# A change to a kernel

A Trainium2 kernel in raw Bass. Each change is traced through the code before it is run; then its result is given, and at the end why.

## The inputs

From the reference program:

~~~python
kernel_name = 'mk_gnn_resnorm_d4_gnn_r16_69f51c'
~~~

The reference program's inputs, by name, type and shape:

~~~text
x: float32 [6250, 128]
src: int32 [206250]
dst: int32 [206250]
edge_attr_16: float32 [206250, 16]
L0_gnn_W: float32 [128, 128]
L0_gnn_edge_w: float32 [16, 128]
L0_gnn_b: float32 [128]
L1_gnn_W_l: float32 [128, 128]
L1_gnn_b_l: float32 [128]
L1_gnn_W_r: float32 [128, 128]
L2_gnn_weight: float32 [128, 128]
L2_gnn_bias: float32 [128]
L3_gnn_gcn_w: float32 [128, 128]
L3_gnn_gcn_b: float32 [128]
L3_gnn_lin_w: float32 [128, 128]
L3_gnn_lin_b: float32 [128]
L3_gnn_gate_w: float32 [128, 128]
L3_gnn_gate_b: float32 [128]
L3_gnn_bn_gamma: float32 [128]
L3_gnn_bn_beta: float32 [128]
~~~

## The kernel

This version passes the check below. Parts that the changes do not touch are left out, as marked.

~~~python
from contextlib import ExitStack
import concourse.bass as bass
from concourse import mybir
F32 = mybir.dt.float32
F16 = mybir.dt.float16
I32 = mybir.dt.int32
ALU = mybir.AluOpType
ACT = mybir.ActivationFunctionType
AX = mybir.AxisListType
N = 6250
E = 206250
D = 128
ED = 16
P = 128
NB = -(-N // P)
NP = NB * P
T8 = 8
SN = 32
# ... lines 19 to 41 left out
BT = 7
NT = NB // BT
CH = 16
CN = CH * SN
NPAIR = NP // (2 * CN)
TAIL = NP - 2 * NPAIR * CN
SCALE = 1024.0
LAST = N - (NB - 1) * P
NCH = 2 * NPAIR + 1
XT_CUT = NT // 2 + 1
CB = CN // P
# ... lines 53 to 55 left out
NCK = NA // CHJ
# ... lines 57 to 62 left out
REDO_ROWS = 3 + 3 * NT
NJOB = NH - 2
(W_L0, W_L1, W_R1, W_L2, W_GCN, W_LIN, W_GATE) = range(7)
(B_L0, B_L1, B_L2, B_GCN, B_LIN, B_GATE, BN_GAMMA, BN_BETA) = range(8)
def in_loop_jobs():
    folds, turns, lins, sums = {}, {}, {}, {}
    done = [0] * NCK
    ready, to_turn, to_lin = [], [], []
# ... lines 71 to 92 left out
FOLDS, TURNS_X, LINS, SUMS, DONE = in_loop_jobs()
LAST_JOBS = [(NCK - 1, b, min(JB, LB - b)) for b in range(DONE[NCK - 1], LB, JB)] + [(NCK - 1, LB, NL)]
# ... lines 95 to 103 left out
def build(nc, xT_d, x_d, ea_d, src_d, dst_d, next_d, edges_d, firstq_d, first16_d, half_d, w_d, vec_d, out_d):
    ctx = ExitStack()
    with ctx:
        def sb(name, shape, dt=F32):
            return ctx.enter_context(nc.sbuf_tensor(name, shape, dt))
# ... lines 109 to 119 left out
        ones = sb("ones", [P, P])
        ident16 = sb("ident16", [P, P], F16)
        wts = sb("wts", [P, 7, D])
        vecs = sb("vecs", [P, 8, D])
# ... lines 124 to 164 left out
        first16_f = scratch[:, 2 * QN:2 * QN + NPB * FN].rearrange("p (b j) -> p b j", j=FN)
        at = [BIG[:, 0:CH * NB * SN], BIG[:, CH * NB * SN:]]
        yT = sb("yT", [P, YW])
        parts = yT[:, 0:NP].bitcast(F16).rearrange("p (b s f) -> p s b f", s=2, f=D)
        tmp = sb("tmp", [P, 5, BT * D])
        stage = tmp[:, 0:4, :].rearrange("p a b -> p (a b)")[:, 0:NB * SN].bitcast(F16).rearrange("p (h n) -> p h n", h=2)
        flat = tmp[:, :, :].rearrange("p a b -> p (a b)")
        xn = [tmp[:, k, :].rearrange("p (b f) -> p b f", f=D) for k in (0, 1)]
# ... lines 173 to 179 stand in the diff
        xn_l = flat[:, 0:NL * D].rearrange("p (b f) -> p b f", f=D)
        xnT_l = flat[:, NL * D:2 * NL * D]
        prep = flat[:, 4 * BT * D:4 * BT * D + 7 * P].rearrange("p (k e) -> p k e", e=P)
        hi_i = prep[:, 0, :].bitcast(I32)
        lo_key = prep[:, 1:3, :]
        key_raw, key_up = prep[:, 3, :], prep[:, 3, :]
        unused = prep[:, 4:7, :]
        g_deg = sb("g_deg", [P, 2, NB])
        fast_deg = sb("fast_deg", [P, 2, NB])
        small = sb("small", [P, 14, NB])
        deg, sdeg, scale_l1, src_l2, dst_l2, src_l3, dst_l3, self_l3 = (small[:, k, :] for k in range(8))
        roots = small[:, 8:11, :]
        on_l1, on_l2, on_l3 = (small[:, k, :] for k in range(11, 14))
        stats = sb("stats", [P, 2, BT, 6])
        mv_turn = sb("mv_turn", [P, 2, BT, 2])
        mean_var = sb("mean_var", [P, NB, 2])
        rstd = sb("rstd", [P, NB])
        shift = sb("shift", [P, NB])
# ... lines 198 to 203 stand in the diff
        before_16 = sb("before_16", [P, NPB])
        first_q = sb("first_q", [P, NPB], I32)
        first_edge = sb("first_edge", [P, NPB], I32)
        below = sb("below", [P, NPB, 3])
        pair_deg = sb("pair_deg", [P, NPB, 2])
        cols_key = sb("cols_key", [P, KW])
        cols_pf = sb("cols_pf", [P, P])
        cols = sb("cols", [P, P + KW], F16)
# ... lines 212 to 215 left out
        rows_d = nc.dram_tensor("rows", [NP, 2 * D], F16, kind="Internal").ap()
# ... lines 217 to 223 left out
        g_sum = at[1].bitcast(F32)[:, 0:NP]
        g_block = msg[:, 0, :]
        PB = ctx.enter_context(nc.psum_tensor("pb", [P, 8, 512], F32))
        s_in = {n: sem("in_" + n) for n in ("w", "edge_w", "xT0", "xT1", "vecs", "src", "edges", "firsts", "rows", "x")}
# ... lines 228 to 264 left out
        s_norm = sems("norm_", "sqrt recip ready")
        s_walk = {2: sems("walk2_", "xn0 xn1 xs0 xs1 hi0 hi1 lo yb0 yb1"),
                  3: sems("walk3_", "xn0 xn1 xs0 xs1 hi0 hi1 lo tp0 tp1 xnT lin y st0 st1"),
                  4: sems("walk4_", "xn0 xn1 st0 st1")}
        S = sems("dense_", "at0 at1 main0 main1 evac0 evac1 lin0 lin1 y0 y1 stats0 stats1")
        s_deg = sems("deg_", "pairs col root")
        s_gated = sems("gated_", "z0 z1 zt0 zt1 zts0 zts1 gate0 gate1 g0 g1 mix0 mix1")
        s_off = sem("fast_path_off_known")
        s_g = [sems("general0_", "in gathered0 place ew msg hot mm sum used done")] + 3 * [
            sems("general_", "table in gathered1 gathered2 gathered3 place msg hot mm sum used block lin done")]
        s_bn = sem("bn_dve")
        s_bn_pe = sem("bn_pe")
        s_bn_act = sem("bn_act")
        s_bn_pool = sem("bn_pool")
        s_x3 = sem("x3_back")
        block = ctx.enter_context(nc.Block())
        LAST_BANK = [0] + [(1, 4, 5)[i % 3] for i in range(NCK - 1)]
        def needs(q):
            return (min(CB * q + CB, NB) * P - 1) // CD + 1 if (min(CB * q + CB, NB) * P - 1) // CD < NCK - 1 else NCK - 1
# ... lines 284 to 291 left out
        def walk(eng, fn):
            with eng.Fori(0, NT // 2) as p:
                for s in range(2):
                    fn(2 * p + s, s, p)
            if NT % 2:
                fn(NT - 1, 0, NT // 2)
        def walk_ahead(eng, ahead, fn):
            assert NT % 2
            ahead(0, 0, 0)
            with eng.Fori(0, NT // 2) as p:
# ... lines 302 to 305 left out
            fn(NT - 1, 0, NT // 2)
        def of(k, c, p):
            return (k - 2) * (NPAIR + 1 - c) + p
        def job_bank(n):
            return PB[:, 2 + (n + 1) % 2, WIN:WIN + CD]
        def group(a, g):
            return a[:, GB * g:GB * g + GB, :]
        def piece_of(r, size):
            return ring[r][:, 0:CHJ * size * SN].rearrange("p (h n) -> p h n", h=CHJ)
        def blocks(a, t):
            return a[:, bass.ds(t * BT, BT), :]
        def chunks(eng, fn):
            with eng.Fori(0, NPAIR) as p:
# ... lines 319 to 325 stand in the diff
        def off(eng):
            eng.wait_ge(s_off, 12)
            return eng.value_load(off_i[0:1, 0:1], min_val=0, max_val=1)
        def general_sync(sp, k, g_off):
            g = s_g[k]
            before = max(k - 1, 0)
            with sp.If(g_off > 0):
                if k == 0:
                    sp.wait_ge(s_pe, NH + 1)
                    sp.wait_ge(s_msg, 2 * NH)
                else:
                    if k == 1:
                        sp.wait_ge(s_redo["dve"], REDO_ROWS + 5 * NT)
                    else:
                        sp.wait_ge(s_walk[k]["lo"], NT)
                    for part_of in range(2):
                        sp.dma_start(rows_d[:, part_of * D:part_of * D + D].rearrange("(b p) f -> p b f", p=P), parts_v[part_of]).then_inc(g["table"], 16)
                with sp.Fori(0, NH) as n:
                    sp.wait_ge(g["used"], before * NH + n)
                    sp.dma_start(g_src[:, :], src_d[:, bass.ds(n * T8, T8)]).then_inc(g["in"], 16)
                    sp.dma_start(g_dst[:, :], dst_d[:, bass.ds(n * T8, T8)]).then_inc(g["in"], 16)
                    if k == 0:
                        sp.dma_start(ea[:, 0, :], ea_d[bass.ds(n, 1), :, :].rearrange("o p n -> (o p) n")).then_inc(g["in"], 16)
                sp.wait_ge(g["done"], before + 1)
        def general_pool(pool, k, g_off):
            g = s_g[k]
            before = max(k - 1, 0)
            with pool.If(g_off > 0):
                if k > 0:
                    pool.wait_ge(g["table"], 32 * (before + 1))
                with pool.Fori(0, NH) as n:
                    pool.wait_ge(g["in"], before * NH * loads(k) + n * loads(k) + loads(k))
                    pool.sem_inc(s_seen, 1)
                    for t in range(T8):
                        nc.gpsimd.indirect_dma_start(g_rows[k][:, t, :], None, rows_d if k > 0 else xw_d,
                                                     bass.IndirectOffsetOnAxis(ap=g_src[:, t:t + 1], axis=0)).then_inc(g[f"gathered{k}"], 16)
        def loads(k):
            return 48 if k == 0 else 32
        def general_pe(pe, k, g_off):
            g = s_g[k]
            before = max(k - 1, 0)
            with pe.If(g_off > 0):
# ... lines 368 to 392 left out
                if k > 0:
                    with pe.Fori(0, NB) as b:
                        pe.wait_ge(g["block"], before * NB + b + 1)
                        pe.wait_ge(g["lin"], before * NB + b)
                        nc.tensor.matmul(PB[:, 4, 0:D], g_block, wts[:, WGT[k], :], start=True, stop=True).then_inc(g["mm"], 1)
                pe.wait_ge(g["done"], before + 1)
        def general_dve(v, k, g_off):
            g = s_g[k]
            before = max(k - 1, 0)
            with v.If(g_off > 0):
# ... lines 403 to 405 left out
                else:
                    if k == 1:
                        v.wait_ge(s_redo["dve"], REDO_ROWS + 5 * NT)
                    if k == 2:
                        for s in range(2):
                            v.wait_ge(s_walk[k][f"yb{s}"], TURNS[s])
                    if k == 3:
                        v.wait_ge(s_walk[k]["y"], 2 * NT)
                    nc.vector.memset(g_sum, 0.0)
                with v.Fori(0, NH) as n:
# ... lines 416 to 419 left out
                    nc.vector.tensor_scalar(g_pad[:, :], g_place[:, 0, :], float(N), float(4 * NP), ALU.is_ge, ALU.mult).then_inc(g["place"], 1)
                    v.wait_ge(g["place"], before * NH * (NB + 3) + n * (NB + 3) + 2)
                    nc.vector.tensor_tensor(g_place[:, 1, :], g_place[:, 1, :], g_pad[:, :], ALU.add).then_inc(g["place"], 1)
                    if k == 0:
                        v.wait_ge(g["ew"], n + 1)
                        v.wait_ge(g[f"gathered{k}"], n * (16 * T8) + 16 * T8)
                        for q in range(2):
                            nc.vector.tensor_tensor(msg[:, 4 * q:4 * q + 4, :], PB[:, q, :].rearrange("p (t f) -> p t f", f=D), g_rows[0][:, 4 * q:4 * q + 4, :], ALU.mult).then_inc(g["msg"], 1)
                    with v.Fori(0, NB) as b:
# ... lines 429 to 432 left out
                        else:
                            nc.vector.tensor_tensor(g_hot_src, cols_pf[:, :].unsqueeze(1).broadcast_to([P, T8, P]), g_place[:, 1, :].unsqueeze(2).broadcast_to([P, T8, P]), ALU.is_equal).then_inc(g["hot"], 1)
                        v.wait_ge(g["mm"], before * (NH + 1) * NB + n * NB + b + 1)
                        nc.vector.tensor_scalar(g_place[:, :, :], g_place[:, :, :], float(-P), None, ALU.add).then_inc(g["place"], 1)
                        v.wait_ge(g["sum"], before * NH * NB + n * NB + b)
                        if k == 0:
                            nc.vector.tensor_tensor(x[:, bass.ds(b, 1), :], x[:, bass.ds(b, 1), :], PB[:, 2:3, 0:D], ALU.add)
                            nc.vector.tensor_tensor(g_deg[:, :, bass.ds(b, 1)], g_deg[:, :, bass.ds(b, 1)], PB[:, 3, 0:2].unsqueeze(2), ALU.add).then_inc(g["sum"], 1)
                        else:
                            nc.vector.tensor_tensor(g_sum[:, bass.ds(b * P, P)], g_sum[:, bass.ds(b * P, P)], PB[:, 2, 0:P], ALU.add).then_inc(g["sum"], 1)
# ... lines 443 to 446 left out
                if k > 0:
                    with v.Fori(0, NB) as b:
                        v.wait_ge(g["mm"], before * (NH + 1) * NB + NH * NB + b)
                        nc.vector.tensor_copy(g_block, g_sum[:, bass.ds(b * P, P)]).then_inc(g["block"], 1)
                        v.wait_ge(g["mm"], before * (NH + 1) * NB + NH * NB + b + 1)
                        nc.vector.scalar_tensor_tensor(out=Y_OF[k][:, bass.ds(b, 1), :].rearrange("p o f -> p (o f)"), in0=PB[:, 4, 0:D], scalar=DST_SCALE[k][:, bass.ds(b, 1)],
                                                       in1=Y_OF[k][:, bass.ds(b, 1), :].rearrange("p o f -> p (o f)"), op0=ALU.mult, op1=ALU.add).then_inc(g["lin"], 1)
                    v.wait_ge(g["lin"], (before + 1) * NB)
                v.sem_inc(g["done"], 1)
        @block.sync
        def _(sp):
# ... lines 458 to 464 left out
            sp.dma_start(half_i, half_d.broadcast_to([P, NH])).then_inc(s_in["edges"], 16)
# ... lines 466 to 476 left out
            sp.dma_start(next_i, next_d).then_inc(s_in["rows"], 16)
# ... lines 478 to 490 left out
            with nc.allow_non_contiguous_dma(reason="6400 counts, once"):
                sp.dma_start(deg_d.rearrange("(b p a) -> p b a", p=P, a=2), pair_deg[:, :, :]).then_inc(s_degst, 16)
                sp.wait_ge(s_degst, 16)
                sp.dma_start(fast_deg[:, 1, :], deg_d[0:NP].rearrange("(b p) -> p b", p=P)).then_inc(s_degin, 16)
# ... lines 495 to 504 left out
            with sp.If(g_off > 0):
                sp.wait_ge(s_redo["dve"], 1)
                sp.dma_start(x[:, 0:NB - 1, :], x_d[0:(NB - 1) * P, :].rearrange("(b p) f -> p b f", p=P)).then_inc(s_redo["x"], 16)
                sp.dma_start(x[0:LAST, NB - 1, :], x_d[(NB - 1) * P:N, :]).then_inc(s_redo["x"], 16)
            general_sync(sp, 0, g_off)
            general_sync(sp, 1, g_off)
            for k in (2, 3):
                general_sync(sp, k, g_off)
                def load(p, cs, nb):
                    for c in cs:
                        sp.wait_ge(S[f"main{c}"], of(k, c, p))
                        nh = nb * P // SN
                        sp.dma_start(at_d_of(c, nh), at_d[bass.ds(2 * CH * p + CH * c, nh), :, :].rearrange("h p n -> p h n")).then_inc(S[f"at{c}"], 16)
# ... lines 518 to 520 left out
            for c in range(2):
                sp.wait_ge(S[f"main{c}"], of(4, c, 0))
                sp.wait_ge(s_walk[3][f"st{c}"], 16 * TURNS[c])
            sp.dma_start(x3b, x3_d.rearrange("(b p) f -> p b f", p=P)).then_inc(s_x3, 16)
            Wk = s_walk[4]
            def store(t, s, p):
                sp.wait_ge(Wk[f"xn{s}"], p + 1)
                if p is NT // 2 and s == 0:
                    sp.dma_start(out_d[t * BT * P:(NB - 1) * P, :].rearrange("(b p) f -> p b f", p=P), xn[s][:, 0:BT - 1, :]).then_inc(Wk[f"st{s}"], 16)
                    sp.dma_start(out_d[(NB - 1) * P:N, :], xn[s][0:LAST, BT - 1, :]).then_inc(Wk[f"st{s}"], 16)
                else:
                    sp.dma_start(out_d[bass.ds(t * (BT * P), BT * P), :].rearrange("(b p) f -> p b f", p=P), xn[s]).then_inc(Wk[f"st{s}"], 16)
            walk(sp, store)
            sp.wait_ge(Wk["st0"], 16 * (NT // 2 + 2 * (NT % 2)))
            sp.wait_ge(Wk["st1"], 16 * TURNS[1])
        @block.gpsimd
        def _(pool):
# ... lines 538 to 551 left out
            nc.gpsimd.memset(eps_ln[:, 3:4], 0.0)
            nc.gpsimd.iota(valid[:, :], [[0, 1]], base=0, channel_multiplier=1, allow_small_or_imprecise_dtypes=True).then_inc(s_const, 1)
            for b in range(NPB):
# ... lines 555 to 557 left out
                nc.gpsimd.indirect_dma_start(first16_i[:, b, :], None, first16_d,
                                             bass.IndirectOffsetOnAxis(ap=first_q[:, b:b + 1], axis=0)).then_inc(s_f16, 16)
            def slots_in(b):
# ... lines 561 to 563 left out
                nc.gpsimd.indirect_dma_start(slots[:, b % 2, :, :].rearrange("p e k -> p (e k)"), None, edges_d,
                                             bass.IndirectOffsetOnAxis(ap=first_edge[:, b:b + 1], axis=0)).then_inc(s_slot[b % 2], 16)
            pool.wait_ge(s_tab, 5)
            pool.wait_ge(s_rowxw, 2 * NT)
# ... lines 568 to 573 left out
            for n in range(NH):
# ... lines 575 to 577 left out
                for t in range(n * T8, min(n * T8 + T8, ET)):
                    nc.gpsimd.indirect_dma_start(gath[:, T8 * (n % NG) + t % T8, :], None, xw_d,
                                                 bass.IndirectOffsetOnAxis(ap=src_i[:, t:t + 1], axis=0)).then_inc(s_gath[n % NG], 16)
# ... lines 581 to 584 left out
            general_pool(pool, 1, g_off)
            for k, bias in ((2, B_L2), (3, None)):
                Wk = s_walk[k]
                def residual(t, s, p):
                    pool.wait_ge(Wk[f"xn{s}"], p + 1)
                    if k < 3:
                        nc.gpsimd.tensor_tensor(blocks(y, t), xn[s], vecs[:, bias, :].unsqueeze(1).broadcast_to([P, BT, D]), ALU.add).then_inc(Wk[f"yb{s}"], 1)
                    else:
# ... lines 593 to 600 stand in the diff
            nc.vector.tensor_copy(firstq_f, firstq_i).then_inc(s_tab, 1)
            v.wait_ge(s_const, 1)
            v.wait_ge(s_tab, 1)
            for b in range(NPB):
                if b >= 4:
                    v.wait_ge(s_cut, b - 3)
                last = nc.vector.tensor_scalar(less[:, b % 4 * QN:b % 4 * QN + QN - 1], firstq_f[:, 1:QN], pair_dst[:, b:b + 1], None, ALU.is_lt, ALU.add, accum_out=before_q[:, b:b + 1]).then_inc(s_cut, 1)
                if b % 5 == 4:
                    v.wait_ge(s_cut, b + 1)
                    nc.vector.tensor_scalar(first_q[:, b - 4:b + 1], before_q[:, b - 4:b + 1], float(FN), None, ALU.mult).then_inc(s_q, 1)
            v.wait_ge(s_in["w"], 32)
            nc.vector.tensor_copy(yT[:, :], bias_l0[:, 0:1].broadcast_to([P, YW]))
            v.wait_ge(s_in["edges"], 48)
            nc.vector.tensor_tensor(rel[:, :].rearrange("p (n t) -> p n t", t=T8), dst_i.rearrange("p (n t) -> p n t", t=T8),
                                    half_i.unsqueeze(2).broadcast_to([P, NH, T8]), ALU.subtract).then_inc(s_tab, 1)
            v.wait_ge(s_f16, 16 * NPB)
            nc.vector.tensor_tensor(first16_f[:, :, 1:FN], first16_i[:, :, 1:FN], pair_dst[:, :].unsqueeze(2).broadcast_to([P, NPB, FN - 1]), ALU.is_lt).then_inc(s_tab, 1)
            v.wait_ge(s_tab, 3)
            nc.vector.tensor_reduce(out=before_16[:, :], in_=first16_f[:, :, 1:FN], axis=AX.X, op=ALU.add).then_inc(s_tab, 1)
            v.wait_ge(s_tab, 4)
            nc.vector.scalar_tensor_tensor(out=before_16[:, :], in0=before_q[:, :], scalar=float(FN), in1=before_16[:, :], op0=ALU.mult, op1=ALU.add).then_inc(s_cut, 1)
            v.wait_ge(s_cut, NPB + 1)
            nc.vector.tensor_scalar(first_edge[:, :], before_16[:, :], float(2 * FE), None, ALU.mult).then_inc(s_tab, 1)
# ... lines 624 to 628 left out
            def window_hot(n):
                at_tile = T8 * (n % 2)
                nc.vector.tensor_tensor(hot_win[:, at_tile:at_tile + T8, :], cols_pf[:, 0:WIN].unsqueeze(1).broadcast_to([P, T8, WIN]),
                                        rel[:, n * T8:n * T8 + T8].unsqueeze(2).broadcast_to([P, T8, WIN]), ALU.is_equal).then_inc(s_hotw, 1)
            cuts = [NPB + 1]
            def cut_step(instruction):
                instruction.then_inc(s_cut, 1)
                cuts[0] += 1
            def split_slots(b):
# ... lines 638 to 648 left out
                nc.vector.tensor_scalar(lo_key[:, 1, :], key_up, float(KW), None, ALU.min).then_inc(s_prep, 1)
# ... lines 650 to 653 left out
            def hots(j):
# ... lines 655 to 661 left out
                nc.vector.tensor_tensor(hot_key[:, at_pair:at_pair + NPR, :], cols[:, P:P + KW].unsqueeze(1).broadcast_to([P, NPR, KW]),
                                        lokeyT[:, b % 3, P + c:P + c + NPR].unsqueeze(2).broadcast_to([P, NPR, KW]), ALU.is_equal).then_inc(s_hot, 1)
# ... lines 664 to 672 left out
            def job_out(m):
                bank = job_bank(m)
                if m in FOLDS:
                    g = FOLDS[m]
                    if g == 0:
                        v.wait_ge(s_in["x"], 32)
                        v.wait_ge(s_in["vecs"], 16)
# ... lines 680 to 682 left out
                elif m in LINS:
                    g = LINS[m]
                    nc.vector.tensor_tensor(group(x, g), bank[:, 0:GB * P].rearrange("p (b f) -> p b f", f=D), vecs[:, B_L1, :].unsqueeze(1).broadcast_to([P, GB, D]), ALU.add).then_inc(s_jev, 1)
# ... lines 686 to 693 left out
            def fold_shift(n):
                if n - 5 in FOLDS:
# ... lines 696 to 698 left out
                    nc.vector.scalar_tensor_tensor(out=shift[:, at_g], in0=mean_var[:, at_g, 0], scalar=-1.0, in1=rstd[:, at_g], op0=ALU.mult, op1=ALU.mult).then_inc(s_frs, 1)
            def fold_stats(n):
# ... lines 701 to 714 left out
                if n - 4 in FOLDS:
                    g = FOLDS[n - 4]
                    v.wait_ge(s_fsq, g + 1)
                    nc.vector.reciprocal(rstd[:, GB * g:GB * g + GB], rstd[:, GB * g:GB * g + GB]).then_inc(s_frs, 1)
                if n - 6 in FOLDS:
                    g = FOLDS[n - 6]
                    v.wait_ge(s_fhi, g + 1)
                    nc.vector.scalar_tensor_tensor(out=group(parts_v[1], g), in0=xn_g, scalar=SCALE, in1=group(parts_v[0], g), op0=ALU.mult, op1=ALU.subtract).then_inc(s_part, 1)
            window_hot(0)
            for n in range(NH):
                v.wait_ge(s_pe, n + 1)
                v.wait_ge(s_gath[n % NG], 16 * T8 * (n // NG) + 16 * min(T8, ET - n * T8))
                for q in range(2):
                    nc.vector.tensor_tensor(msg[:, T8 * (n % 2) + 4 * q:T8 * (n % 2) + 4 * q + 4, :], PB[:, q, :].rearrange("p (t f) -> p t f", f=D),
                                            gath[:, T8 * (n % NG) + 4 * q:T8 * (n % NG) + 4 * q + 4, :], ALU.mult).then_inc(s_msg, 1)
# ... lines 730 to 822 left out
            def y_out(q):
                nb = min(CB, NB - CB * q)
                v.wait_ge(s_ylin, q + 1)
                for b in range(nb):
                    row = x[:, CB * q + b, :]
                    last = nc.vector.scalar_tensor_tensor(out=row, in0=PB[:, 2 + q % 2, b * P:b * P + P], scalar=scale_l1[:, CB * q + b:CB * q + b + 1], in1=row, op0=ALU.mult, op1=ALU.add)
                last.then_inc(s_y, 1)
            def y_stats(q):
                nb = min(CB, NB - CB * q)
# ... lines 832 to 854 left out
            def redo_stats(done):
                for t in range(NT):
# ... lines 857 to 859 left out
                    v.wait_ge(s_redo["dve"], done + 2 * t + 1)
# ... lines 861 to 863 left out
                    v.wait_ge(s_redo["dve"], done + 2 * t + 2)
            def norm(k):
                v.wait_ge(s_norm["sqrt"], k - 1)
                nc.vector.reciprocal(rstd[:, :], rstd[:, :]).then_inc(s_norm["recip"], 1)
                v.wait_ge(s_norm["recip"], k - 1)
                nc.vector.scalar_tensor_tensor(out=shift[:, :], in0=mean_var[:, :, 0], scalar=-1.0, in1=rstd[:, :], op0=ALU.mult, op1=ALU.mult).then_inc(s_norm["ready"], 1)
            g_off = off(v)
            v.wait_ge(s_yst, 2 * NCH)
            with v.If(g_off > 0):
                nc.vector.memset(x[:, NB - 1, :], 0.0).then_inc(s_redo["dve"], 1)
                v.wait_ge(s_redo["x"], 32)
                for t in range(NT):
                    nc.vector.tensor_tensor(blocks(x, t), blocks(x, t), vecs[:, B_L0, :].unsqueeze(1).broadcast_to([P, BT, D]), ALU.add).then_inc(s_redo["dve"], 1)
                v.wait_ge(s_redo["dve"], 1 + NT)
            general_dve(v, 0, g_off)
            with v.If(g_off > 0):
                redo_stats(1 + NT)
                v.wait_ge(s_redo["act"], 1)
                nc.vector.reciprocal(rstd[:, :], rstd[:, :]).then_inc(s_redo["dve"], 1)
                v.wait_ge(s_redo["dve"], REDO_ROWS - 1)
                nc.vector.scalar_tensor_tensor(out=shift[:, :], in0=mean_var[:, :, 0], scalar=-1.0, in1=rstd[:, :], op0=ALU.mult, op1=ALU.mult).then_inc(s_redo["dve"], 1)
                for t in range(NT):
                    at_t = REDO_ROWS + 5 * t
                    v.wait_ge(s_redo["act"], 2 + 2 * t)
                    nc.vector.tensor_scalar(xs[0], xn[0], SCALE, None, ALU.mult).then_inc(s_redo["dve"], 1)
# ... lines 889 to 893 left out
                    nc.vector.tensor_tensor(blocks(parts_v[1], t), xs[0], blocks(parts_v[0], t), ALU.subtract).then_inc(s_redo["dve"], 1)
# ... lines 895 to 898 left out
                    v.wait_ge(s_redo["dve"], at_t + 4)
                    nc.vector.tensor_tensor(blocks(x, t), blocks(x, t), vecs[:, B_L1, :].unsqueeze(1).broadcast_to([P, BT, D]), ALU.add).then_inc(s_redo["dve"], 1)
# ... lines 901 to 904 left out
            for k in (2, 3):
                norm(k)
                Wk = s_walk[k]
                def scaled(t, s, p):
# ... lines 909 to 912 left out
                    nc.vector.tensor_tensor(xs[s], xn[s], SRC_SCALE[k][:, bass.ds(t * BT, BT)].unsqueeze(2).broadcast_to([P, BT, D]), ALU.mult).then_inc(Wk[f"xs{s}"], 1)
                def split(t, s, p):
# ... lines 915 to 921 left out
                    nc.vector.tensor_tensor(blocks(parts_v[1], t), xs[s], blocks(parts_v[0], t), ALU.subtract).then_inc(Wk["lo"], 1)
# ... lines 923 to 933 left out
                def dense(p, cs, nb):
                    at_block = [CB * (2 * p + c) for c in range(2)]
                    for c in cs:
                        v.wait_ge(S[f"lin{c}"], of(k, c, p + 1))
                        if k == 3:
                            v.wait_ge(s_gated[f"zt{c}"], p)
                            v.wait_ge(s_gated[f"mix{c}"], 5 * p)
                        for b in range(nb):
                            row = y[:, bass.ds(at_block[c] + b, 1), :].rearrange("p o f -> p (o f)")
                            last = nc.vector.scalar_tensor_tensor(out=zpre[c][:, b * P:b * P + P] if k == 3 else row, in0=PB[:, 4 + c, b * P:b * P + P],
                                                                  scalar=ON_SCALE[k][:, bass.ds(at_block[c] + b, 1)], in1=row, op0=ALU.mult, op1=ALU.add)
                        last.then_inc(S[f"y{c}"], 1)
                    if k == 3:
                        for c in cs:
                            n = nb * P
                            v.wait_ge(s_gated[f"gate{c}"], p + 1)
                            nc.vector.tensor_tensor(gate[c][:, 0:n].rearrange("p (b f) -> p b f", f=D), PB[:, 6 + c, 0:n].rearrange("p (b f) -> p b f", f=D),
                                                    vecs[:, B_GATE, :].unsqueeze(1).broadcast_to([P, nb, D]), ALU.add).then_inc(s_gated[f"mix{c}"], 1)
                    for c in cs:
                        if k < 3:
                            v.wait_ge(S[f"y{c}"], of(k, c, p + 1))
                            v.sem_inc(s_seen, 1)
                            for b in range(nb):
                                last = nc.vector.bn_stats(stats[:, c, b, :], y[:, bass.ds(at_block[c] + b, 1), :].rearrange("p o f -> p (o f)"))
                            last.then_inc(S[f"stats{c}"], 1)
                            v.wait_ge(S[f"stats{c}"], 3 * of(k, c, p) + 1)
                            v.sem_inc(s_seen, 1)
                            for b in range(nb):
                                last = nc.vector.bn_aggr(mv_turn[:, c, b, :], stats[:, c, b, :])
                            last.then_inc(S[f"stats{c}"], 1)
                            v.wait_ge(S[f"stats{c}"], 3 * of(k, c, p) + 2)
                            nc.vector.tensor_copy(mean_var[:, bass.ds(at_block[c], nb), :], mv_turn[:, c, 0:nb, :]).then_inc(S[f"stats{c}"], 1)
                        else:
                            n = nb * P
                            xl = x[:, bass.ds(at_block[c], nb), :].rearrange("p b f -> p (b f)")
                            v.wait_ge(s_gated[f"z{c}"], p + 1)
                            v.wait_ge(s_gated[f"zt{c}"], p + 1)
                            nc.vector.tensor_tensor(zpre[c][:, 0:n], zpre[c][:, 0:n], xl, ALU.subtract).then_inc(s_gated[f"mix{c}"], 1)
                            v.wait_ge(s_gated[f"mix{c}"], 5 * p + 2)
                            v.wait_ge(s_gated[f"g{c}"], p + 1)
                            nc.vector.tensor_tensor(zpre[c][:, 0:n], zpre[c][:, 0:n], gate[c][:, 0:n], ALU.mult).then_inc(s_gated[f"mix{c}"], 1)
                            v.wait_ge(s_gated[f"mix{c}"], 5 * p + 3)
                            nc.vector.tensor_tensor(zpre[c][:, 0:n], zpre[c][:, 0:n], xl, ALU.add).then_inc(s_gated[f"mix{c}"], 1)
                            v.wait_ge(s_gated[f"mix{c}"], 5 * p + 4)
                            nc.vector.tensor_scalar(xl, zpre[c][:, 0:n], 0.0, None, ALU.max).then_inc(s_gated[f"mix{c}"], 1)
                chunks(v, dense)
            step = [0]
# ... lines 981 to 1020 stand in the diff
            for t in range(NT):
                if t in (0, XT_CUT):
                    pe.wait_ge(s_in[f"xT{int(t > 0)}"], 16)
                for b in range(BT):
                    if b % 4 == 0 and t >= 2:
                        pe.wait_ge(s_rowev, 2 * (t - 2) + b // 4 + 1)
                    last = nc.tensor.matmul(PB[:, 2 * (t % 2) + b // 4, b % 4 * P:b % 4 * P + P], xT[:, (t * BT + b) * P:(t * BT + b + 1) * P], wts[:, W_L0, :], start=True, stop=True)
                    if b in (3, BT - 1):
# ... lines 1029 to 1046 left out
            def job(n):
# ... lines 1048 to 1055 left out
                elif n in TURNS_X:
# ... lines 1057 to 1059 left out
                elif n in LINS:
# ... lines 1061 to 1064 left out
                elif n in SUMS:
                    c, b0, size = SUMS[n]
                    i = JOB_AT[n]
                    pe.wait_ge(s_part, -(-(b0 + size) // GB))
# ... lines 1069 to 1090 left out
            pe.wait_ge(s_rowev, 2 * NT)
# ... lines 1092 to 1123 left out
            nc.tensor.matmul(PB[:, 7, 0:3 + NG1], ones[:, :], flags[:, :], start=True, stop=True).then_inc(s_off, 1)
            def last_piece(at_job):
                c, b0, size = LAST_JOBS[at_job]
# ... lines 1127 to 1130 left out
                pe.wait_ge(s_part, NG1 + int(b0 + size > LB))
# ... lines 1132 to 1140 left out
            def y_linear(q):
                nb = min(CB, NB - CB * q)
# ... lines 1143 to 1178 left out
            with pe.If(g_off > 0):
# ... lines 1180 to 1188 left out
                pe.wait_ge(s_redo["dve"], REDO_ROWS + 5 * NT)
            general_pe(pe, 1, g_off)
            pe.wait_ge(s_y, NCH)
            for k in (2, 3):
# ... lines 1193 to 1207 left out
                if k == 3:
                    walk_ahead(pe, turned, linear)
                    pe.wait_ge(Wk["lo"], NT)
                    pe.wait_ge(Wk["y"], 2 * NT)
                general_pe(pe, k, g_off)
                def dense(p, cs, nb, late=None):
                    n = nb * P
                    for c in cs:
                        pe.wait_ge(S[f"at{c}"], 16 * of(k, c, p + 1))
                        pe.wait_ge(S[f"evac{c}"], of(k, c, p))
                        if late and c == 0 and len(cs) == 1:
                            turned_z(*late)
                        for b in range(NB):
                            if late and c == len(cs) - 1 and b == NB // 4:
# ... lines 1222 to 1228 left out
                        if late and c == 0 and len(cs) == 2:
                            turned_z(*late)
                    for c in cs:
                        pe.wait_ge(S[f"evac{c}"], of(k, c, p + 1))
                        pe.wait_ge(S[f"y{c}"], of(k, c, p))
                        for b in range(nb):
                            last = nc.tensor.matmul(PB[:, 4 + c, b * P:b * P + P], aggT[c][:, b * P:b * P + P], wts[:, WGT[k], :], start=True, stop=True)
                        last.then_inc(S[f"lin{c}"], 1)
                def turned_z(p, cs, nb):
                    for c in cs:
                        pe.wait_ge(s_gated[f"z{c}"], p + 1)
                        pe.wait_ge(s_gated[f"zts{c}"], p)
                        for b in range(nb):
                            last = nc.tensor.transpose(PB[:, 2 + c, b * P:b * P + P], zpre[c][:, b * P:b * P + P], ident[:, :])
                        last.then_inc(s_gated[f"zt{c}"], 1)
                def gate_products(p, cs, nb):
                    for c in cs:
                        pe.wait_ge(s_gated[f"g{c}"], p)
                        pe.wait_ge(s_gated[f"zts{c}"], p + 1)
                        for b in range(nb):
                            last = nc.tensor.matmul(PB[:, 6 + c, b * P:b * P + P], zT[c][:, b * P:b * P + P], wts[:, W_GATE, :], start=True, stop=True)
                        last.then_inc(s_gated[f"gate{c}"], 1)
                if k < 3:
                    chunks(pe, dense)
                else:
                    dense(0, (0, 1), CB, late=None)
                    with pe.Fori(1, NPAIR) as p:
                        dense(p, (0, 1), CB, late=(p - 1, (0, 1), CB))
# ... lines 1257 to 1266 stand in the diff
                for q, nb in ((0, 4), (1, BT - 4)):
                    act.wait_ge(s_rowxw, 2 * t + q + 1)
                    if t >= 2 and q == 0:
                        act.wait_ge(s_rowst[t % 2], 16 * (t // 2))
                    nc.scalar.copy(xwS[:, T8 * (t % 2) + 4 * q:T8 * (t % 2) + 4 * q + nb, :], PB[:, 2 * (t % 2) + q, 0:nb * P].rearrange("p (b n) -> p b n", n=P)).then_inc(s_rowev, 1)
            act.wait_ge(s_const, 2)
            act.dma_start(x[:, 0:NB - 1, :], x_d[0:(NB - 1) * P, :].rearrange("(b p) f -> p b f", p=P)).then_inc(s_in["x"], 16)
            act.dma_start(x[0:LAST, NB - 1, :], x_d[(NB - 1) * P:N, :]).then_inc(s_in["x"], 16)
            act.dma_start(vecs[:, :, :], vec_d.broadcast_to([P, 8, D])).then_inc(s_in["vecs"], 16)
# ... lines 1276 to 1287 left out
            for n in range(NH):
# ... lines 1289 to 1302 left out
                if n - 4 in FOLDS:
                    g = FOLDS[n - 4]
                    act.wait_ge(s_fst, 2 * g + 2)
                    nc.scalar.activation(rstd[:, GB * g:GB * g + GB], mean_var[:, GB * g:GB * g + GB, 1], ACT.Sqrt, bias=eps_ln[:, 1:2]).then_inc(s_fsq, 1)
                if n - 5 in FOLDS:
# ... lines 1308 to 1312 left out
                    for b in range(GB):
                        last = nc.scalar.activation(xn_g[:, b, :], x[:, GB * g + b, :], ACT.Identity, scale=rstd[:, GB * g + b:GB * g + b + 1], bias=shift[:, GB * g + b:GB * g + b + 1])
# ... lines 1315 to 1320 left out
            nc.scalar.activation(rstd[:, LB:NB], mean_var[:, LB:NB, 1], ACT.Sqrt, bias=eps_ln[:, 1:2]).then_inc(s_lact, 1)
            act.wait_ge(s_lx, 5)
            for b in range(NL):
                last = nc.scalar.activation(xn_l[:, b, :], x[:, LB + b, :], ACT.Identity, scale=rstd[:, LB + b:LB + b + 1], bias=shift[:, LB + b:LB + b + 1])
            last.then_inc(s_lact, 1)
            act.wait_ge(s_lact, 2)
            nc.scalar.activation(parts_v[0][:, LB:NB, :], xn_l, ACT.Copy, scale=SCALE).then_inc(s_lact, 1)
            act.wait_ge(s_lpe, 2)
            nc.scalar.copy(xnT_l, PB[:, 3, 0:NL * P]).then_inc(s_lact, 1)
            act.wait_ge(s_deg["root"], 3)
            nc.scalar.activation(roots, roots, ACT.Sqrt).then_inc(s_deg["root"], 1)
# ... lines 1332 to 1339 stand in the diff
                nc.scalar.activation(rstd[:, :], mean_var[:, :, 1], ACT.Sqrt, bias=eps_ln[:, 1:2]).then_inc(s_norm["sqrt"], 1)
            def rows(k, t, s, p):
                Wk = s_walk[k]
                for n in {1: ("tp", "xs", "yb"), 2: ("xs", "yb"), 3: ("tp", "xs"), 4: ()}[k]:
                    act.wait_ge(Wk[f"{n}{s}"], p)
                if k >= 3:
                    act.wait_ge(Wk[f"st{s}"], 16 * p)
                for b in range(BT):
                    last = nc.scalar.activation(xn[s][:, b, :], BN_SRC[k][:, bass.ds(t * BT + b, 1), :].rearrange("p o f -> p (o f)"), ACT.Identity,
                                                scale=rstd[:, bass.ds(t * BT + b, 1)], bias=shift[:, bass.ds(t * BT + b, 1)])
                last.then_inc(Wk[f"xn{s}"], 1)
            g_off = off(act)
            with act.If(g_off > 0):
                act.wait_ge(s_redo["dve"], REDO_ROWS - 2)
                nc.scalar.activation(rstd[:, :], mean_var[:, :, 1], ACT.Sqrt, bias=eps_ln[:, 1:2]).then_inc(s_redo["act"], 1)
                for t in range(NT):
                    act.wait_ge(s_redo["dve"], REDO_ROWS + 5 * t)
                    for b in range(t * BT, t * BT + BT):
                        last = nc.scalar.activation(xn[0][:, b - t * BT, :], x[:, b, :], ACT.Identity, scale=rstd[:, b:b + 1], bias=shift[:, b:b + 1])
                    last.then_inc(s_redo["act"], 1)
                    act.wait_ge(s_redo["dve"], REDO_ROWS + 5 * t + 1)
                    nc.scalar.copy(blocks(parts_v[0], t), xs[0]).then_inc(s_redo["act"], 1)
                act.wait_ge(s_deg["root"], 13)
                nc.scalar.activation(roots, roots, ACT.Sqrt).then_inc(s_deg["root"], 1)
                act.wait_ge(s_redo["dve"], REDO_ROWS + 5 * NT + 2 * NT)
            for k in (2, 3):
                Wk = s_walk[k]
                norm(k)
                act.wait_ge(s_norm["ready"], k - 1)
                def high_part(t, s, p):
                    act.wait_ge(Wk[f"xs{s}"], p + 1)
                    nc.scalar.copy(blocks(parts_v[0], t), xs[s]).then_inc(Wk[f"hi{s}"], 1)
                walk_ahead(act, lambda t, s, p: rows(k, t, s, p), high_part)
                act.wait_ge(Wk["lo"], NT)
# ... lines 1374 to 1378 left out
                def dense(p, cs, nb):
                    n = nb * P
                    for c in cs:
# ... lines 1382 to 1384 left out
                    if k == 3:
                        for c in cs:
                            act.wait_ge(S[f"y{c}"], of(k, c, p + 1))
                            nc.scalar.activation(zpre[c][:, 0:n], zpre[c][:, 0:n], ACT.Tanh).then_inc(s_gated[f"z{c}"], 1)
                        for c in cs:
                            act.wait_ge(s_gated[f"zt{c}"], p + 1)
                            act.wait_ge(s_gated[f"gate{c}"], p)
                            nc.scalar.copy(zT[c][:, 0:n], PB[:, 2 + c, 0:n]).then_inc(s_gated[f"zts{c}"], 1)
                        for c in cs:
                            act.wait_ge(s_gated[f"gate{c}"], p + 1)
# ... lines 1395 to 1407 stand in the diff
    xT = np.zeros((D, NP), np.float32)
    xT[:, :N] = x.T
    src = np.zeros(T * P, np.int32)
    src[:E] = a["src"]
    dst = np.full(T * P, NP, np.int32)
    dst[:E] = a["dst"]
    edges = np.zeros((T * P + P, 2), np.int32)
    edges[:E, 0] = a["src"]
# ... lines 1416 to 1430 left out
    return {
# ... lines 1432 to 1436 left out
        "in_next": np.ascontiguousarray(np.append(dst[1:], NP).astype(np.int32).reshape(T, P).T),
# ... lines 1438 to 1454 left out
~~~

## The check

Each version is built for the chip and then run in the instruction-level simulator with its race detector on. The run must end, and the outputs must be finite and agree with the reference within bounds. A version can fail by a data race, a semaphore race, a deadlock, NaN or inf, wrong values, a read of memory that it has not written, or a refusal by the build. The simulator fills memory that was never written with NaN and refuses most reads of bytes that still belong to an earlier tile. The race detector takes semaphore waits and drains, with what follows from them, as order. Queue order serves between TensorE's matmuls and transposes, except in the row-tile case below; on another engine it does not order a compute instruction's write after an earlier compute instruction's read, whatever the distance. It also counts as data races, when nothing orders them, two engines on one PSUM bank and 32-partition quadrant, reads included; two matmuls from different row tiles of one tiling mode into one bank and quadrant; and two Pool instructions in which different Q7 cores both read or both write the same 16 partitions, the cores being counted from each operand's start partition. A wait on an engine's compute instruction covers its earlier compute instructions. Most reads of SBUF or PSUM bytes last written under another tensor's name are refused, padding included.

## Change 1, to the kernel above

~~~diff
--- before.py
+++ after.py
@@ -173,7 +173,7 @@
         xs = [tmp[:, k, :].rearrange("p (b f) -> p b f", f=D) for k in (2, 3)]
         xnT = tmp[:, 4, :].rearrange("p (b f) -> p b f", f=D)
         aggT, zpre, zT, gate = ([flat[:, (2 * k + c) * CN:(2 * k + c + 1) * CN] for c in range(2)] for k in range(4))
-        bn_row = flat[:, 0:4 * D].rearrange("p (k f) -> p k f", f=D)
+        bn_row = flat[:, 2 * BT * D:2 * BT * D + 4 * D].rearrange("p (k f) -> p k f", f=D)
         less = flat[:, NB * SN:NB * SN + T]
         ring.append(flat[:, NB * SN:NB * SN + CHJ * JB * SN // 2].bitcast(F16))
         assert NB * SN + CHJ * JB * SN // 2 <= 4 * BT * D
@@ -198,6 +198,7 @@
         bias_l0 = sb("bias_l0", [P, 1])
         eps_ln = sb("eps_ln", [P, 4])
         valid = sb("valid", [P, 1])
+        low_rows = sb("low_rows", [P, 1])
         pair_dst = sb("pair_dst", [P, NPB])
         pair_key = sb("pair_key", [P, NPB])
         before_q = sb("before_q", [P, NPB])
@@ -319,7 +320,12 @@
                 fn(p, (0, 1), CB)
             fn(NPAIR, (0,), TAIL // P)
         big32 = BIG[:, :].bitcast(F32)
-        sq = big32[:, 0:NP].rearrange("p (b f) -> p b f", f=D)
+        off_pivot = wts[:, 0:4, :]
+        twice_1, lane_rows = wts[:, 0:2, :], wts[:, 2:4, :]
+        sum_1 = vecs[:, 0:2, :]
+        sum_2 = flat[:, 8 * CN:8 * CN + 2 * D].rearrange("p (k f) -> p k f", f=D)
+        POOL_ALL = 2 + 6 * 2 * NPAIR + 5 + 1
+        aggr_at, shift_at = [], []
         x3b = big32[:, NP:2 * NP].rearrange("p (b f) -> p b f", f=D)
         xT = y_room[:, 0:NB, :].rearrange("p b f -> p (b f)")
         xwS = gath
@@ -593,8 +599,37 @@
                         pool.dma_start(x3_d[bass.ds(t * (BT * P), BT * P), :].rearrange("(b p) f -> p b f", p=P), xn[s]).then_inc(Wk[f"st{s}"], 16)
                 walk(pool, residual)
                 general_pool(pool, k, g_off)
-            pool.wait_ge(s_x3, 16)
-            nc.gpsimd.tensor_tensor(x3b, x3b, vecs[:, BN_BETA, :].unsqueeze(1).broadcast_to([P, NB, D]), ALU.add).then_inc(s_bn_pool, 1)
+            pool.wait_ge(s_walk[3]["y"], 2 * NT)
+            nc.gpsimd.memset(sum_1, 0.0)
+            nc.gpsimd.memset(sum_2, 0.0)
+            nc.gpsimd.tensor_scalar(valid[:, :], valid[:, :], float(LAST), None, ALU.is_lt).then_inc(s_bn_pool, 1)
+            pool.wait_ge(s_bn_pool, 1)
+            nc.gpsimd.tensor_scalar(low_rows[:, :], valid[:, :], float(NB // 2), None, ALU.add).then_inc(s_bn_pool, 1)
+            pool.wait_ge(s_bn_pool, 2)
+            def moments(p, cs, nb):
+                for c in cs:
+                    done = 2 + 6 * (2 * p + c)
+                    n = min(2, nb)
+                    pool.wait_ge(s_gated[f"mix{c}"], 5 * p + 5)
+                    for h in range(0, nb, 2):
+                        last = nc.gpsimd.tensor_tensor(off_pivot[:, h:h + n, :], x[:, bass.ds(CB * (2 * p + c) + h, n), :], x[:, 0:n, :], ALU.subtract)
+                    last.then_inc(s_bn_pool, 1)
+                    pool.wait_ge(s_bn_pool, done + 1)
+                    if nb == 1:
+                        nc.gpsimd.tensor_scalar(off_pivot[:, 0:1, :], off_pivot[:, 0:1, :], valid[:, :], None, ALU.mult).then_inc(s_bn_pool, 1)
+                        pool.wait_ge(s_bn_pool, done + 2)
+                        done += 1
+                    for k, total in enumerate((sum_1, sum_2)):
+                        for h in range(0, nb, 2):
+                            nc.gpsimd.tensor_tensor(total[:, 0:n, :], total[:, 0:n, :], off_pivot[:, h:h + n, :], ALU.add).then_inc(s_bn_pool, 1)
+                            done += 1
+                            pool.wait_ge(s_bn_pool, done + 1)
+                        if k == 0:
+                            nc.gpsimd.tensor_tensor(off_pivot[:, 0:nb, :], off_pivot[:, 0:nb, :], off_pivot[:, 0:nb, :], ALU.mult).then_inc(s_bn_pool, 1)
+                            done += 1
+                            pool.wait_ge(s_bn_pool, done + 1)
+            chunks(pool, moments)
+            nc.gpsimd.tensor_scalar(off_pivot[:, 0:2, :], sum_1, 2.0, None, ALU.mult).then_inc(s_bn_pool, 1)
         @block.vector
         def _(v):
             v.wait_ge(s_in["firsts"], 16)
@@ -981,40 +1016,62 @@
             def bn(instruction):
                 instruction.then_inc(s_bn, 1)
                 step[0] += 1
-            for c in range(2):
-                v.wait_ge(s_gated[f"mix{c}"], 5 * (NPAIR + 1 - c))
-            bn(nc.vector.tensor_scalar(valid[:, :], valid[:, :], float(LAST), None, ALU.is_lt))
-            v.wait_ge(s_bn, 1)
-            bn(nc.vector.tensor_scalar(x[:, NB - 1, :], x[:, NB - 1, :], valid[:, :], None, ALU.mult))
-            v.wait_ge(s_bn, 2)
-            bn(nc.vector.tensor_reduce(out=bn_row[:, 0, :], in_=x[:, :, :].rearrange("p b f -> p f b"), axis=AX.X, op=ALU.add))
+            def bn_at(instruction):
+                bn(instruction)
+                return step[0]
+            mean, k_row, b_row = bn_row[:, 0, :], bn_row[:, 3, :], bn_row[:, 1, :]
+            v.wait_ge(s_bn_pool, POOL_ALL)
+            for h, rows_of in enumerate((low_rows[:, :], float(NB // 2))):
+                last = nc.vector.scalar_tensor_tensor(out=lane_rows[:, h, :], in0=x[:, h, :], scalar=rows_of, in1=sum_1[:, h, :], op0=ALU.mult, op1=ALU.add)
+            bn(last)
             v.wait_ge(s_bn_pe, 1)
-            bn(nc.vector.tensor_scalar(bn_row[:, 1, :], PB[:, 0, 0:D], 1.0 / N, None, ALU.mult))
+            bn(nc.vector.tensor_scalar(mean, PB[:, 0, 0:D], 1.0 / N, None, ALU.mult))
+            bn(nc.vector.scalar_tensor_tensor(out=lane_rows, in0=PB[:, 0, 0:D].unsqueeze(1).broadcast_to([P, 2, D]), scalar=1.0 / N, in1=x[:, 0:2, :], op0=ALU.mult, op1=ALU.subtract))
+            v.wait_ge(s_bn, 3)
+            for h, rows_of in enumerate((low_rows[:, :], float(NB // 2))):
+                last = nc.vector.scalar_tensor_tensor(out=twice_1[:, h, :], in0=lane_rows[:, h, :], scalar=rows_of, in1=twice_1[:, h, :], op0=ALU.mult, op1=ALU.subtract)
+            bn(last)
             v.wait_ge(s_bn, 4)
-            bn(nc.vector.tensor_tensor(y[:, :, :], x[:, :, :], bn_row[:, 1, :].unsqueeze(1).broadcast_to([P, NB, D]), ALU.subtract))
+            bn(nc.vector.tensor_tensor(twice_1, twice_1, lane_rows, ALU.mult))
             v.wait_ge(s_bn, 5)
-            bn(nc.vector.tensor_scalar(y[:, NB - 1, :], y[:, NB - 1, :], valid[:, :], None, ALU.mult))
+            bn(nc.vector.tensor_tensor(twice_1, twice_1, sum_2, ALU.add))
             v.wait_ge(s_bn_act, 1)
-            bn(nc.vector.tensor_reduce(out=bn_row[:, 2, :], in_=sq.rearrange("p b f -> p f b"), axis=AX.X, op=ALU.add))
-            v.wait_ge(s_bn_act, 2)
-            bn(nc.vector.reciprocal(bn_row[:, 3, :], bn_row[:, 3, :]))
+            bn(nc.vector.reciprocal(k_row, k_row))
+            v.wait_ge(s_bn, 7)
+            bn(nc.vector.tensor_tensor(k_row, k_row, vecs[:, BN_GAMMA, :], ALU.mult))
             v.wait_ge(s_bn, 8)
-            bn(nc.vector.tensor_tensor(bn_row[:, 3, :], bn_row[:, 3, :], vecs[:, BN_GAMMA, :], ALU.mult))
+            bn(nc.vector.tensor_tensor(b_row, mean, k_row, ALU.mult))
             v.wait_ge(s_bn, 9)
-            bn(nc.vector.tensor_tensor(y[:, :, :], y[:, :, :], bn_row[:, 3, :].unsqueeze(1).broadcast_to([P, NB, D]), ALU.mult))
+            bn(nc.vector.tensor_tensor(b_row, vecs[:, BN_BETA, :], b_row, ALU.subtract))
             v.wait_ge(s_bn, 10)
-            v.wait_ge(s_bn_pool, 1)
-            bn(nc.vector.tensor_tensor(y[:, :, :], y[:, :, :], x3b, ALU.add))
-            v.wait_ge(s_bn, 11)
-            for b0 in range(0, NB, BT):
-                for b in range(BT):
-                    last = nc.vector.bn_stats(stats[:, b0 // BT % 2, b, :], y[:, b0 + b, :])
-                bn(last)
-                v.wait_ge(s_bn, step[0])
-                for b in range(BT):
-                    last = nc.vector.bn_aggr(mean_var[:, b0 + b, :], stats[:, b0 // BT % 2, b, :])
-            bn(last)
-            norm(4)
+            v.wait_ge(s_x3, 16)
+            def wide(row):
+                return row.unsqueeze(1).broadcast_to([P, BT, D])
+            scaled_at, sum_at = [], []
+            for t in range(NT + 2):
+                at_t = slice((t - 2) * BT, (t - 1) * BT)
+                if t < NT:
+                    nc.vector.tensor_tensor(blocks(y, t), blocks(x, t), wide(k_row), ALU.mult)
+                    scaled_at.append(bn_at(nc.vector.tensor_tensor(blocks(x3b, t), blocks(x3b, t), wide(b_row), ALU.add)))
+                if t >= 2:
+                    v.wait_ge(s_bn_act, t)
+                    recip_at = bn_at(nc.vector.reciprocal(rstd[:, at_t], rstd[:, at_t]))
+                if 1 <= t <= NT:
+                    v.wait_ge(s_bn, sum_at[t - 1])
+                    for b in range(BT):
+                        last = nc.vector.bn_stats(stats[:, t % 2, b, :], y[:, (t - 1) * BT + b, :])
+                    stats_at = bn_at(last)
+                if t >= 2:
+                    v.wait_ge(s_bn, recip_at)
+                    shift_at.append(bn_at(nc.vector.scalar_tensor_tensor(out=shift[:, at_t], in0=mean_var[:, at_t, 0], scalar=-1.0, in1=rstd[:, at_t], op0=ALU.mult, op1=ALU.mult)))
+                if t < NT:
+                    v.wait_ge(s_bn, scaled_at[t])
+                    sum_at.append(bn_at(nc.vector.tensor_tensor(blocks(y, t), blocks(y, t), blocks(x3b, t), ALU.add)))
+                if 1 <= t <= NT:
+                    v.wait_ge(s_bn, stats_at)
+                    for b in range(BT):
+                        last = nc.vector.bn_aggr(mean_var[:, (t - 1) * BT + b, :], stats[:, t % 2, b, :])
+                    aggr_at.append(bn_at(last))
         @block.tensor
         def _(pe):
             pe.wait_ge(s_in["w"], 32)
@@ -1257,10 +1314,12 @@
                     dense(NPAIR, (0,), TAIL // P, late=(NPAIR - 1, (0, 1), CB))
                     turned_z(NPAIR, (0,), TAIL // P)
                     gate_products(NPAIR, (0,), TAIL // P)
-            pe.wait_ge(s_bn, 3)
-            nc.tensor.matmul(PB[:, 0, 0:D], ones[:, :], bn_row[:, 0, :], start=True, stop=True).then_inc(s_bn_pe, 1)
-            pe.wait_ge(s_bn, 7)
-            nc.tensor.matmul(PB[:, 1, 0:D], ones[:, :], bn_row[:, 2, :], start=True, stop=True).then_inc(s_bn_pe, 1)
+            pe.wait_ge(s_bn, 1)
+            nc.tensor.matmul(PB[:, 0, 0:D], ones[:, :], lane_rows[:, 0, :], start=True, stop=False)
+            nc.tensor.matmul(PB[:, 0, 0:D], ones[:, :], lane_rows[:, 1, :], start=False, stop=True).then_inc(s_bn_pe, 1)
+            pe.wait_ge(s_bn, 6)
+            nc.tensor.matmul(PB[:, 1, 0:D], ones[:, :], twice_1[:, 0, :], start=True, stop=False)
+            nc.tensor.matmul(PB[:, 1, 0:D], ones[:, :], twice_1[:, 1, :], start=False, stop=True).then_inc(s_bn_pe, 1)
         @block.scalar
         def _(act):
             for t in range(NT):
@@ -1332,8 +1391,6 @@
             def norm(k):
                 if k == 2:
                     act.wait_ge(s_yst, 2 * NCH)
-                elif k == 4:
-                    act.wait_ge(s_bn, 11 + NT + 1)
                 else:
                     for c in range(2):
                         act.wait_ge(S[f"stats{c}"], 3 * of(k, c, 0))
@@ -1395,13 +1452,14 @@
                             act.wait_ge(s_gated[f"mix{c}"], 5 * p + 1)
                             nc.scalar.activation(gate[c][:, 0:n], gate[c][:, 0:n], ACT.Sigmoid).then_inc(s_gated[f"g{c}"], 1)
                 chunks(act, dense)
-            act.wait_ge(s_bn, 6)
-            nc.scalar.activation(sq, y[:, :, :], ACT.Square).then_inc(s_bn_act, 1)
             act.wait_ge(s_bn_pe, 2)
             nc.scalar.activation(bn_row[:, 3, :], PB[:, 1, 0:D], ACT.Sqrt, scale=1.0 / N, bias=eps_ln[:, 1:2]).then_inc(s_bn_act, 1)
-            norm(4)
-            act.wait_ge(s_norm["ready"], 3)
-            walk(act, lambda t, s, p: rows(4, t, s, p))
+            for t in range(NT):
+                at_t = slice(t * BT, t * BT + BT)
+                act.wait_ge(s_bn, aggr_at[t])
+                nc.scalar.activation(rstd[:, at_t], mean_var[:, at_t, 1], ACT.Sqrt, bias=eps_ln[:, 1:2]).then_inc(s_bn_act, 1)
+                act.wait_ge(s_bn, shift_at[t])
+                rows(4, t, t % 2, t // 2)
 def layout(a):
     import numpy as np
     x = np.asarray(a["x"])
~~~

### Trace

1. Hunks in diff order.
 - `bn_row` moves to `flat[1792:2304]`.
 - `low_rows` [P,1] is new.
 - `sq` goes. `off_pivot`=`wts[:,0:4]`, `twice_1`=`wts[:,0:2]`, `lane_rows`=`wts[:,2:4]`, `sum_1`=`vecs[:,0:2]`, `sum_2`=`flat[4096:4352]`, `POOL_ALL` and two Python lists arrive.
 - Pool: the beta add on `x3b` is replaced by running moments (`s_bn_pool`, waits on `mix`).
 - Vector: new BN algebra, then a pipelined loop over `NT` (`s_bn`, `stats`, `mean_var`, `rstd`, `shift`, `y`, `x3b`).
 - Tensor: four matmuls in banks 0 and 1.
 - Scalar: the k=4 norm branch, `sq` and `norm(4)` go; a per-turn Sqrt plus `rows(4, ...)` comes.

2. Constants: NB=49, NP=6272, NT=7, CN=512, CB=4, NPAIR=6, TAIL=128, LAST=106. Pool increments: 2 at the start. A full chunk gives subtraction 1, two adds, square 1, two adds = 6; twelve chunks give 72. The tail (nb=1) gives 1 + mask 1 + add 1 + square 1 + add 1 = 5. The final doubling is 1. Total 80, and `POOL_ALL` = 2+72+5+1 = 80.

3. Pool waits by hand. p=0, c=0: `done`=2; subtraction reaches 3, wait 3; adds 4 and 5, square 6, adds 7 and 8, each waited. c=1: `done`=8, first wait 9. Middle, p=3, c=1: `done`=44, waits 45 to 50. Tail p=6: `done`=74, wait 75, mask 76 with `done + 2`=76, then 77, 78, 79; the doubling makes 80. The two memsets carry no increment, but the `valid` instruction after them does and is waited at 1, which covers them. Cores are not a problem: every operand starts at partition 0, and each dependent pair has a wait between, as the Trainium skill's GPSIMD page demands where cores differ.

4. Does Pool read `x` too early? The last write of a chunk is `tensor_scalar(xl, ...)`, the fifth `mix{c}` of the trip (gate add, subtract, multiply, add, max). Pool waits `5 * p + 5`. The pivot `x[:, 0:n, :]` is blocks 0 and 1, final after the first chunk's wait, and not written again. Closed.

5. Is `wts[:, 0:4]` still needed? Indices 0 to 3 are W_L0, W_L1, W_R1, W_L2. The first Pool write follows mix0>=5, which on DVE follows `gate0`, a PE matmul of k=3, later than every k=2 matmul. The `WGT` table is left out; in k=3 the names left are GCN, LIN and GATE (4 to 6). `vecs[:,0:2]` is B_L0, B_L1, read by earlier DVE code; the memset waits for `s_walk[3]["y"]` at 14, after those reads. The dense phase reads row 5 of vecs (B_GATE). Both views keep their tensor's name.

6. Does `sum_2` collide? `gate[1]` ends at 8*512=4096; tmp holds 4480 words, so 4096..4352 fits. It lies in `xnT` (3584..4480). PE reads `xnT` for the walk-3 linear, and `y` at 14 comes after those; the memset waits on it. Lines around 923-933 are left out, but PE's own wait shows the same total, 2*NT. Walk 4 uses only `xn`, words 0..1792.

7. Does the new `bn_row` collide? Words 1792..2304 lie on the end of `zpre[1]` and the start of `zT[0]`. Its first writer waits `POOL_ALL`, which contains mix1>=30 and mix0>=35. Those follow the transposes, the zT copies and the gate matmuls. `xn[1]` ends at 1792, so walk 4 leaves `k_row` and `b_row` alone; at the old place rows(4,0) would have hit them.

8. Algebra. Slot 0 collects blocks 0,2 of each chunk: 24, plus the tail under `valid`; slot 1 collects 24. `low_rows` = valid+24 and `float(NB // 2)`=24 match. Step 1: pivot*n+S1, the true sum. With d=mean−pivot: step 4 gives n·d−2·S1, step 5 times d, step 6 plus S2: the centred square sum. The tail is masked before it is added and squared, so S1 and S2 agree with n. Rows total 48*128+106=6250. Then b_row = beta − mean·k, and y = x·k + (x3+b_row). Correct.

9. DVE, PE and ACT order for the statistics. Step 1's increment covers both lane_rows writes; PE waits 1. Steps 2, 3 wait s_bn_pe 1, which covers both matmuls, so overwriting `lane_rows` is ordered. `v.wait_ge(s_bn, 3)`, 4, 5 precede steps 4, 5, 6. PE waits 6. ACT waits s_bn_pe 2 before reading bank 1; then reciprocal is 7, gamma 8, product 9, subtraction 10, each waited. Banks 0 and 1: PE waited the last evac of each in dense, so ACT no longer reads there. While DVE reads bank 0, PE can only write bank 1 after step 6. The accumulating pair has one `start=True` per bank, sound under the PSUM page's first_mm rule. Step 3 has one PSUM and one SBUF input, within the limit of one PSUM tensor.

10. Pipelined loop. t=0: x3b is 11, wait 11, sum 12. t=1: x3b 13, wait 12, stats of block group 0 is 14, wait 13, sum 15, wait 14, aggr 16. t=2: x3b 17, `v.wait_ge(s_bn_act, 2)`, reciprocal 18, wait 15, stats 19, wait 18, shift 20, wait 17, sum 21, wait 19, aggr 22. ACT: k_row Sqrt is 1, turn-0 Sqrt is 2 after aggr 16. Counts agree; at t=8 DVE wants 8 = 1+7.

11. Does reuse of `stats[:, 1]` at t=3 race with aggr 16 reading it? The wait on `sum_at[2]`=21 precedes the write and covers 16. At t=4 half 0 was read by aggr 22; `sum_at[3]` is later. `rstd` and `shift` slices of different turns are disjoint. ACT's Sqrt over old rstd follows ACT's walk-3 reads through xn, dense and s_bn. The unincremented `y` scaling precedes `scaled_at[t]`, so the sum sees it.

12. Deadlock? ACT at turn t waits `shift_at[t]`, made in DVE trip t+2; DVE first needs Sqrt t+1 in trip t+3. `rows(4, t, t % 2, t // 2)` waits st{s}>=16*(t//2): t=2 wants one store of slot 0, which SP issues after xn0>=1. t=6 wants 48 after three stores. SP's x3b load depends on walk 3 and main only. Closed.

13. Removed parts: both sides of `norm(4)`, the `ready` wait and the `sq` writer go together. Pool no longer touches `x3b`; DVE waits `s_x3` before its add. `aggr_at` is filled by the vector function, written above the scalar one; that fits if bodies run in order. Pool's `valid` scalar is fp32 [P,1]; Pool touches no PSUM. Pool's in-place `valid` write is late, and iota's increment lies upstream of the walk. SBUF growth is one [P,1] tensor; the total cannot be formed.

14. Weighing: no fault on the printed lines. The riskiest new access is Pool writing `wts[:, 0:4]` during layer 3's dense phase, closed by `pool.wait_ge(s_gated[f"mix{c}"], 5 * p + 5)` behind the PE gate matmul. Residual risk is the hidden `WGT` table and builder limits. A pass is forecast.

Verdict before the run: it passes the check (chance of passing: 84 in 100).

### Result

The version passed the check. It also gave the right result on a Trainium2 chip.

## Why change 1 passed

A near version failed with a data race:

~~~text
RaceCondition: Single-core race (core 0)
WRITE(tmp) without proper synchronization with prior op READ(tmp) which is DVE instruction #2375, but this WRITE is only synchronized with DVE instructions through #2365.
Prior Instruction I-14879 : DVE TensorTensor out=[dt.float32@big_set+8960:[[25088, 128], [1, 896]]] in=[dt.float32@big_set+8960:[[25088, 128], [1, 896]], dt.float32@tmp_set+128:[[4480, 128], [0, 7], [1, 128]]] op=AluOpType.add  update:S[bn_dve]++1
[cut]
~~~

From that version to this one:

~~~diff
--- before.py
+++ after.py
@@ -174,5 +174,5 @@
         xnT = tmp[:, 4, :].rearrange("p (b f) -> p b f", f=D)
         aggT, zpre, zT, gate = ([flat[:, (2 * k + c) * CN:(2 * k + c + 1) * CN] for c in range(2)] for k in range(4))
-        bn_row = flat[:, 0:4 * D].rearrange("p (k f) -> p k f", f=D)
+        bn_row = flat[:, 2 * BT * D:2 * BT * D + 4 * D].rearrange("p (k f) -> p k f", f=D)
         less = flat[:, NB * SN:NB * SN + T]
         ring.append(flat[:, NB * SN:NB * SN + CHJ * JB * SN // 2].bitcast(F16))
~~~

The overlapped tail lets ACT fill `xn[0]`, tmp words 0 to 895, while DVE still reads `b_row` and `k_row`. `rows(4, ...)` for turn 0 starts after `act.wait_ge(s_bn, shift_at[0])`, value 20, in DVE trip 2, but `wide(k_row)` and `wide(b_row)` are read until trip 6. Safety comes from placement: `bn_row = flat[:, 2 * BT * D:2 * BT * D + 4 * D]` covers words 1792 to 2303, above both `xn` slots.

The near version kept `flat[:, 0:4 * D]`, so `b_row` lay at words 128 to 255. Its message shows exactly that read (`tmp_set+128`, seven-fold broadcast). The other operand, `big_set+8960`, is 6272 + 3*896, so the add is that of trip 3. DVE #2365 is likely the turn-0 shift: one sum, seven `bn_aggr`, one multiply and the add give #2375. The writer is not named; likely it is ACT's turn-0 `xn[0]`.

The kernel before the change also had `bn_row` at word 0. There `norm(4)` and the wait on `s_norm["ready"]` put every `bn_row` read before walk 4. The new place also reuses `zpre[1]` and `zT[0]`, and `v.wait_ge(s_bn_pool, POOL_ALL)` orders that.

The trace in hindsight. The forecast was right, and step 7 decided it: "at the old place rows(4,0) would have hit them" is what the near run shows. Step 14 ranked the `wts` write as riskiest instead, though its closing wait is sound. Recounted: Pool total 80, first `shift_at` 20, trip-3 wait 21, 6250 rows. The pass settles, for the check, the doubts resting on left-out lines: the `WGT` table in step 5, the hidden walk code in step 6, and in step 13 the space total; it also settles the body order that fills `aggr_at`. The chip run gave the right result too.

To carry over. When a whole-tensor phase becomes a per-turn pipeline, check every row constant that stays live across the turns against the scratch that another engine now fills early. A wait that covers turn 0 does not cover the constant's reads in later turns.
